# A change to a kernel

A Trainium2 kernel in raw Bass. Each change is traced through the code before it is run; then its result is given, and at the end why.

## The inputs

The reference program's inputs, by name, type and shape:

~~~text
L0_attn_x: float32 [1, 2048, 128]
L0_attn_w_qkv: float32 [128, 16, 192]
L0_attn_b_qkv: float32 [16, 192]
L0_attn_w_out: float32 [16, 64, 128]
L0_attn_b_out: float32 [128]
L0_ffn_Wg: float32 [128, 8]
L0_ffn_bg: float32 [8]
L0_ffn_W1: float32 [8, 128, 512]
L0_ffn_b1: float32 [8, 512]
L0_ffn_W2: float32 [8, 512, 128]
L0_ffn_b2: float32 [8, 128]
L0_c: float32 [1, 128]
L0_wmod: float32 [128, 768]
~~~

## The kernel

This version passes the check below. Parts that the changes do not touch are left out, as marked.

~~~python
import math
from contextlib import ExitStack
import concourse.bass as bass
from concourse import mybir
F32 = mybir.dt.float32
F32R = mybir.dt.float32r
BF16 = mybir.dt.bfloat16
F16 = mybir.dt.float16
ALU = mybir.AluOpType
ACT = mybir.ActivationFunctionType
AX = mybir.AxisListType
P = 128
T = 2048
D = 128
H = 16
DH = 64
NT = T // P
TB = 512
NB = T // TB
TPB = TB // P
E = 8
HID = 512
HC = HID // P
EPS = 1e-5
QKW = 256
NEXT = 4
KA = DH + NEXT
KM = KA + 1
VW = DH + 1
NP = 6
LOW_LEAD = 1
LEAD = 3
SHIFT = math.log(32.0)
CREDIT = 64
STEPS = []
for _b in range(NB):
    for _kt in range(TPB * (_b + 1)):
        _d = max(0, _kt - TPB * _b)
        STEPS.append((_b, _kt, TB * _b + P * _d, TB - P * _d))
NS = len(STEPS)
BLOCK_END = [max(n for n, s in enumerate(STEPS) if s[0] == b) + 1 for b in range(NB)]
CHUNKS = []
for _qt in range(NT):
    for _k0 in range(0, P * (_qt + 1), TB):
        _n = min(TB, P * (_qt + 1) - _k0)
        CHUNKS.append((_qt, _k0, _n, _k0 + _n == P * (_qt + 1)))
NC = len(CHUNKS)
PROJ_AT = [1, 5, 8, 11]
TO_ROPE, TO_SUM, TO_HIGH, TO_LOW = 1, 2, 4, 5
SPLIT_AT = 20
MAX_FROM, MAX_TO = 9, 31
FINAL_AT = MAX_TO
LOW_BY = [int(j % 2 == 1 if j < 12 else j < MAX_TO) for j in range(NS)]
LOW_DONE = [LOW_BY[:_j + 1].count(LOW_BY[_j]) for _j in range(NS)]
LOW_ALL = [LOW_BY.count(0), LOW_BY.count(1)]
CHUNKS_AT = [[] for _ in range(NS)]
for _c in range(NC):
    CHUNKS_AT[MAX_FROM + _c * (MAX_TO - MAX_FROM) // NC].append(_c)
class Head:
    def __init__(self, pair, par):
        self.pair, self.par = pair, par
    def plus(self, n):
        k = self.par + n
        return Head(self.pair + k // 2, k % 2)
    def count(self, per, k):
        return self.pair * (2 * per) + (self.par * per + k + CREDIT)
    def turns(self, per):
        return self.pair * per + (per + CREDIT)
def wait(engine, semaphore, value):
    if not isinstance(value, int) or value > CREDIT:
        engine.wait_ge(semaphore, value)
def build(nc, x, c_col, wmod, cossin, ext, consts, wqk, bqk, wv, bv, wout, bout,
          wg, bg, w1, b1, w2, b2, out):
    ctx = ExitStack()
    with ctx:
        def sb(name, shape, dt):
            return ctx.enter_context(nc.sbuf_tensor(name, shape, dt))
        def ps(name):
            return ctx.enter_context(nc.psum_tensor(name, [P, 2, TB], F32))
        def sem(name):
            return ctx.enter_context(nc.semaphore(name))
        v_dram = nc.dram_tensor("v_scratch", [H, P, NT, 2, DH], F16).ap()
        att_dram = nc.dram_tensor("att_scratch", [T, H * DH], F32).ap()
        ext_dram = nc.dram_tensor("alibi_scratch", [H, 2, NEXT, T], F32R).ap()
        wt_dram = nc.dram_tensor("router_scratch", [E, T], F32).ap()
        psS, psM, psV, psJ = ps("psS"), ps("psM"), ps("psV"), ps("psJ")
        xt = sb("xt", [P, NT, D], F32)
        hTh = sb("hTh", [P, T], F32R)
        hTl = sb("hTl", [P, T], F32R)
        Kx = sb("Kx", [P, 2, T], F32R)
        Qx = sb("Qx", [P, 2, T], F32R)
        Kl = sb("Kl", [P, 2, T], F32R)
        Ql = sb("Ql", [P, 2, T], F32R)
        qk_parts = [sb("qk_parts_0", [P, 2, T], F32R), sb("qk_parts_1", [P, 2, T], F32R)]
        qk = sb("qk", [P, T], F32)
        rope_sin = sb("rope_sin", [P, 2, TB], F32)
        prob = sb("prob", [P, NP, TB], F32)
        cs = sb("cs", [P, 2, T], F32)
        wf = sb("wf", [P, 2, QKW], F32)
        wh = sb("wh", [P, 2, QKW], F32R)
        wl = sb("wl", [P, 2, QKW], F32R)
        bqk_sb = sb("bqk_sb", [P, 2, H], F32)
        v16 = sb("v16", [P, 2, NT, 2 * VW], F16)
        prob_hi = sb("prob_hi", [P, NP, TB], F16)
        prob_lo = sb("prob_lo", [P, NP, TB], F16)
        vscale = sb("vscale", [P, 4], F32)
        att = sb("att", [P, 2, NT, DH], F32)
        eye = sb("eye", [P, P], F32)
        eye16 = sb("eye16", [P, P], BF16)
        maskq = sb("maskq", [P, P], BF16)
        maskk = sb("maskk", [P, P], BF16)
        ones = sb("ones", [P, P], F32)
        mxp = sb("mxp", [P, NT, NB], F32)
        mx = sb("mx", [P, NT], F32)
        negm = sb("negm", [NT, P], F32R)
        rden = sb("rden", [P, TPB], F32)
        ccol = sb("ccol", [P, 4], F32)
        modc = sb("modc", [P, 8], F32)
        ga = sb("ga", [P, D], F32)
        stats = sb("stats", [P, NT, 6], F32)
        mv = sb("mv", [P, NT, 2], F32)
        rstd = sb("rstd", [P, NT], F32)
        brow = sb("brow", [1, 2, D], F32)
        bvc = sb("bvc", [P, 8], F32)
        wg_sb = sb("wg_sb", [P, E], F32)
        bg_sb = sb("bg_sb", [E, 2], F32)
        b1_sb = sb("b1_sb", [P, E * HC], F32)
        b2_sb = sb("b2_sb", [E, D], F32)
        wo_hi = sb("wo_hi", [P, 8 * D], F32R)
        wo_lo = sb("wo_lo", [P, 8 * D], F32R)
        qk_hi, qk_lo = qk_parts[0][:, 0, :], qk_parts[0][:, 1, :]
        stage = qk_parts[1][:].rearrange("p a b -> p (a b)").bitcast(F32)
        gtmp = prob[:, 4, 0:2 * D].rearrange("p (a b) -> p a b", b=D)
        x2 = prob[:, 5, 0:2 * D].rearrange("p (a b) -> p a b", b=D)
        xn2 = prob[:, 5, 2 * D:4 * D].rearrange("p (a b) -> p a b", b=D)
        masks = prob[:, 5, 0:2 * P].rearrange("p (a b) -> p a b", b=P)
        wo_f = stage[:, 0:8 * D]
        w_mod = prob[:, 0:2, :].rearrange("p a b -> p (a b)")[:, 0:6 * D]
        wv_f = att[:, 0, :, :].rearrange("p a b -> p (a b)")
        wv_abs = att[:, 1, :, :].rearrange("p a b -> p (a b)")
        k1h, k1l = (a[:].rearrange("p a b -> p (a b)") for a in (Kx, Qx))
        k2h, k2l = (a[:].rearrange("p a b -> p (a b)") for a in (Kl, Ql))
        w1_f = cs[:].rearrange("p a b -> p (a b)")
        w2_f = stage
        router = qk[0:E, :]
        h2 = prob[:, 0:NB, :].rearrange("p a b -> p (a b)")
        spread = [stage, cs[:].rearrange("p a b -> p (a b)")]
        acc, ctmp = rope_sin[:, 0, :], rope_sin[:, 1, :]
        gacc = att[:, 0, :, :].rearrange("p a b -> p (a b)")[:, 0:TB]
        s_ld = sem("setup_loaded")
        s_ld_tab = sem("tables_loaded")
        s_alibi = sem("alibi_rows_rounded")
        s_alibi_st = sem("alibi_rows_stored")
        s_ld_w1 = sem("expert_weights_1_loaded")
        s_ld_w2 = sem("expert_weights_2_loaded")
        s_v0 = sem("vector_setup_step")
        s_a0 = sem("scalar_setup_step")
        s_p0 = sem("tensor_setup_step")
        s_vproj = sem("value_tile_projected")
        s_vcopy_a = sem("value_tile_copied_by_scalar")
        s_vcopy_v = sem("value_tile_copied_by_vector")
        s_vst = [sem("value_tile_stored_0"), sem("value_tile_stored_1")]
        s_w = [sem("qk_weights_loaded_0"), sem("qk_weights_loaded_1")]
        s_v = [sem("values_loaded_0"), sem("values_loaded_1")]
        s_kx = [sem("high_operands_placed_0"), sem("high_operands_placed_1")]
        s_kq = [sem("low_operands_placed_0"), sem("low_operands_placed_1")]
        s_mrow = [sem("max_row_placed_0"), sem("max_row_placed_1")]
        s_att_st = [sem("attention_stored_0"), sem("attention_stored_1")]
        s_wh = sem("qk_weights_high")
        s_wl = sem("qk_weights_low")
        s_proj = sem("block_projected")
        s_rope = sem("rope_terms")
        s_qk = sem("rope_sum")
        s_hi = sem("qk_high_part")
        s_lo = sem("qk_low_part")
        s_mm = sem("max_chunk_scored")
        s_red = sem("max_chunk_reduced")
        s_m = sem("row_maxima")
        s_mt = sem("row_maxima_turned")
        s_neg = sem("row_maxima_negated")
        s_sc = sem("step_scored")
        s_exp = sem("step_exponentiated")
        s_pl = [sem("step_low_by_vector"), sem("step_low_by_gpsimd")]
        s_pv = sem("step_weighted")
        s_rden = sem("row_sums_inverted")
        s_att = sem("block_normalised")
        looped = [*s_w, *s_v, *s_kx, *s_kq, *s_mrow, *s_att_st, s_wh, s_wl, s_proj, s_rope, s_qk, s_hi, s_lo, s_mm, s_red, s_m, s_mt,
                  s_neg, s_sc, s_exp, *s_pl, s_pv, s_rden, s_att]
        s_at = [sem("attention_tile_loaded_0"), sem("attention_tile_loaded_1")]
        s_atT = sem("attention_tile_turned")
        s_ah = sem("attention_tile_high")
        s_al = sem("attention_tile_low")
        s_y = sem("tile_projected")
        s_x2 = sem("second_norm_step")
        s_xT = sem("normalised_tile_turned")
        s_sq = sem("tile_deviation")
        s_h2 = sem("modulated_tile")
        s_h2h = sem("modulated_block_high")
        s_h2l = sem("modulated_block_low")
        looped += [*s_at, s_atT, s_ah, s_al, s_y, s_x2, s_sq, s_xT, s_h2]
        s_z = sem("router_scored")
        s_ez = sem("router_exp")
        s_r = sem("router_step")
        s_wt_st = sem("router_weights_stored")
        s_wb = [sem("router_weights_spread_0"), sem("router_weights_spread_1")]
        s_fw = sem("expert_weights_split")
        s_fwh = sem("expert_weights_high")
        s_u = sem("hidden_scored")
        s_hf = sem("hidden_relu")
        s_hh = sem("hidden_high")
        s_hl = sem("hidden_low")
        s_dn = sem("hidden_consumed")
        s_o = sem("expert_biases")
        s_c = sem("expert_combined")
        s_yt = sem("output_turned")
        s_out = sem("output_tile")
        s_st = sem("output_stored")
        looped += [*s_wb, s_dn, s_u, s_hf, s_hh, s_hl, s_o, s_c, s_yt, s_out]
        block = ctx.enter_context(nc.Block())
        mark = {}
        ALL = {name: count * H + CREDIT for name, count in
               (("sc", NS), ("exp", NS), ("lo", NB), ("hi", NB), ("rope", 2 * NB), ("att", NB), ("neg", 1), ("pv", NS))}
        def slots(engine, slot):
            slot(Head(-1, 0), False, False, True)
            slot(Head(-1, 1), False, True, True)
            with engine.Fori(0, H // 2 - 1) as pair:
                slot(Head(pair, 0), True, True, True)
                slot(Head(pair, 1), True, True, True)
            slot(Head(H // 2 - 1, 0), True, True, False)
            slot(Head(H // 2 - 1, 1), True, False, False)
        def tiles(engine, step):
            step(Head(0, 0), True, False, False)
            step(Head(0, 1), True, True, False)
            with engine.Fori(1, NT // 2) as pair:
                step(Head(pair, 0), True, True, True)
                step(Head(pair, 1), True, True, True)
            step(Head(NT // 2, 0), False, True, True)
            step(Head(NT // 2, 1), False, False, True)
        def index(h):
            return h.pair * 2 + h.par
        def weights_low(engine, h, j):
            w = STEPS[j][3]
            wait(engine, s_exp, h.count(NS, j + 1))
            wait(engine, s_pv, h.count(NS, j + 1 - NP))
            engine.tensor_tensor(prob_lo[:, j % NP, 0:w], prob[:, j % NP, 0:w], prob_hi[:, j % NP, 0:w],
                                 ALU.subtract).then_inc(s_pl[LOW_BY[j]], 1)
        def hidden(buf, i):
            return buf[:, (i % 4) * TB:(i % 4 + 1) * TB]
        setup_loads = [
            (xt[:], x.rearrange("(n p) d -> p n d", p=P)), (ccol[:, 0:1], c_col), (w_mod, wmod),
            (eye[:], consts[:, 0, :]), (masks, consts[:, 1:3, :]), (wv_f, wv), (wo_f, wout), (bvc[:], bv), (brow[:, 0, :], bout),
            (bqk_sb[:], bqk), (wg_sb[:], wg), (bg_sb[:, 0:1], bg), (b1_sb[:], b1), (b2_sb[:], b2)]
        table_loads = [(stage[:, T:2 * T], ext.rearrange("h s r t -> (h s r) t")), (cs[:], cossin)]
        @block.vector
        def _(dve):
            n = [0]
            def link(ins, name=None):
                n[0] += 1
                ins.then_inc(s_v0, 1)
                dve.wait_ge(s_v0, n[0])
                if name:
                    mark[name] = n[0]
            link(dve.memset(ones[:], 1.0))
            link(dve.memset(mxp[:], -3.0e38))
            link(dve.memset(v16[:], 1.0))
            for par in range(2):
                link(dve.memset(Kx[64:96, par, :].bitcast(F32), 1.0), "ones")
            dve.wait_ge(s_ld, 16 * len(setup_loads))
            link(dve.tensor_copy(eye16[:], eye[:]))
            link(dve.tensor_copy(maskq[:], masks[:, 0, :]))
            link(dve.tensor_copy(maskk[:], masks[:, 1, :]))
            dve.wait_ge(s_a0, 1)
            link(dve.tensor_scalar(ccol[:, 2:3], ccol[:, 1:2], 1.0, None, ALU.add))
            link(dve.reciprocal(ccol[:, 3:4], ccol[:, 2:3]))
            link(dve.tensor_tensor(ccol[:, 1:2], ccol[:, 0:1], ccol[:, 3:4], ALU.mult))
            link(dve.tensor_scalar(gtmp[:, 0, :], ones[:], ccol[:, 1:2], None, ALU.mult), "silu")
            for t in range(NT):
                dve.bn_stats(stats[:, t, :], xt[:, t, :]).then_inc(s_v0, 1)
            n[0] += NT
            dve.wait_ge(s_v0, n[0])
            for t in range(NT):
                dve.bn_aggr(mv[:, t, :], stats[:, t, :]).then_inc(s_v0, 1)
            n[0] += NT
            dve.wait_ge(s_v0, n[0])
            link(dve.tensor_scalar(rstd[:], mv[:, :, 1], EPS, None, ALU.add), "var")
            dve.wait_ge(s_a0, 2)
            link(dve.reciprocal(rstd[:], rstd[:]))
            for t in range(NT):
                dve.tensor_scalar(qk[:, t * D:(t + 1) * D], xt[:, t, :], mv[:, t, 0:1], rstd[:, t:t + 1],
                                  ALU.subtract, ALU.mult).then_inc(s_v0, 1)
                n[0] += 1
                mark["xn", t] = n[0]
            dve.wait_ge(s_p0, 1)
            link(dve.tensor_copy(modc[:, 0:6], psJ[:, 0, 0:6]))
            link(dve.tensor_scalar(modc[:, 1:2], modc[:, 1:2], 1.0, None, ALU.add))
            link(dve.tensor_scalar(modc[:, 4:5], modc[:, 4:5], 1.0, None, ALU.add))
            link(dve.tensor_copy(ga[:], psJ[:, 1, 0:D]), "mod")
            for g, sg, mg in ((ga[:], gtmp[:, 0, :], gtmp[:, 1, :]),
                              (modc[:, 5:6], ccol[:, 2:3], ccol[:, 3:4])):
                link(dve.tensor_scalar(sg, g, 0.0, 2.0, ALU.is_ge, ALU.mult))
                link(dve.tensor_scalar(sg, sg, -1.0, None, ALU.add))
                link(dve.tensor_tensor(mg, g, sg, ALU.mult))
                link(dve.scalar_tensor_tensor(g, mg, 0.25, sg, ALU.max, ALU.mult))
            link(dve.tensor_scalar(bg_sb[:, 1:2], bg_sb[:, 0:1], -1.0, None, ALU.mult), "bg")
            for b in range(NB):
                dve.wait_ge(s_p0, 2 + b)
                if b >= 2:
                    dve.wait_ge(s_a0, b + 1)
                link(dve.tensor_scalar(rope_sin[:, b % 2, :], psS[:, b % 2, :], modc[:, 1:2], modc[:, 0:1],
                                       ALU.mult, ALU.add), ("hT", b))
                dve.wait_ge(s_a0, 3 + b)
                link(dve.tensor_tensor(hTl[:, b * TB:(b + 1) * TB], rope_sin[:, b % 2, :],
                                       hTh[:, b * TB:(b + 1) * TB], ALU.subtract), ("hTl", b))
            bound = ccol[:, 2:3]
            link(dve.tensor_scalar(ccol[:, 3:4], modc[:, 1:2], -1.0, None, ALU.mult))
            link(dve.tensor_tensor(bound, modc[:, 1:2], ccol[:, 3:4], ALU.max))
            link(dve.tensor_scalar(ccol[:, 3:4], modc[:, 0:1], -1.0, None, ALU.mult))
            link(dve.tensor_tensor(ccol[:, 3:4], modc[:, 0:1], ccol[:, 3:4], ALU.max))
            link(dve.scalar_tensor_tensor(bound, bound, math.sqrt(D), ccol[:, 3:4], ALU.mult, ALU.add))
            link(dve.tensor_scalar(gtmp[:, 0, :], ones[:], bound, None, ALU.mult))
            link(dve.scalar_tensor_tensor(wv_abs, wv_f, -1.0, wv_f, ALU.mult, ALU.max), "bound")
            dve.wait_ge(s_p0, 6)
            link(dve.tensor_reduce(vscale[:, 0:1], psM[:].rearrange("p a b -> p (a b)"), AX.X, ALU.max))
            link(dve.tensor_scalar(vscale[:, 1:2], vscale[:, 0:1], 1e-30, 2.0 ** -15, ALU.max, ALU.mult))
            link(dve.reciprocal(vscale[:, 2:3], vscale[:, 1:2]), "scale")
            dve.wait_ge(s_p0, 7)
            link(dve.tensor_tensor(brow[:, 1, :], psJ[0:1, 0, 0:D], brow[:, 0, :], ALU.add), "brow")
            link(dve.tensor_scalar(wo_f, wo_f, vscale[:, 1:2], None, ALU.mult), "wout")
            dve.wait_ge(s_a0, 7)
            link(dve.tensor_tensor(qk_lo[:, 0:H * DH], wv_f, qk_hi[:, 0:H * DH], ALU.subtract), "wvl")
            dve.wait_ge(s_a0, 8)
            link(dve.tensor_tensor(wo_lo[:], wo_f, wo_hi[:], ALU.subtract), "wol")
            for t in range(NT):
                k = t % 2
                dve.wait_ge(s_vcopy_a, t + 1)
                if t >= 2:
                    dve.wait_ge(s_vst[k], 32 * (t // 2))
                dve.scalar_tensor_tensor(prob_lo[:, 2 * k:2 * k + 2, :], (psV if k else psM)[:],
                                         vscale[:, 2:3], prob_hi[:, 2 * k:2 * k + 2, :], ALU.mult,
                                         ALU.subtract).then_inc(s_vcopy_v, 1)
            dve.wait_ge(s_ld_tab, 16 * len(table_loads))
            def rope(g, b):
                t = slice(b * TB, (b + 1) * TB)
                wait(dve, s_proj, g.count(NB, b + 1))
                wait(dve, s_lo, g.count(NB, b + 1 - NB))
                dve.scalar_tensor_tensor(qk[:, t], psJ[:, 0, :], bqk_sb[:, 0, bass.ds(index(g), 1)],
                                         cs[:, 0, t], ALU.add, ALU.mult).then_inc(s_rope, 1)
                wait(dve, s_qk, g.count(NB, b - 1))
                dve.scalar_tensor_tensor(rope_sin[:, b % 2, :], psJ[:, 1, :],
                                         bqk_sb[:, 1, bass.ds(index(g), 1)], cs[:, 1, t],
                                         ALU.add, ALU.mult).then_inc(s_rope, 1)
            def reduce_chunk(g, c):
                qt, k0, w, _ = CHUNKS[c]
                wait(dve, s_mm, g.count(NC, c + 1))
                if c == 0:
                    wait(dve, s_m, g.count(1, 0))
                dve.tensor_reduce(mxp[:, qt, k0 // TB:k0 // TB + 1], psM[:, c % 2, 0:w], AX.X,
                                  ALU.max).then_inc(s_red, 1)
            def maxima(g):
                wait(dve, s_red, g.count(NC, NC))
                dve.tensor_reduce(mx[:], mxp[:], AX.X, ALU.max).then_inc(s_m, 1)
                wait(dve, s_mt, g.count(1, 1))
                wait(dve, s_mrow[g.plus(-1).par], g.plus(-1).turns(16))
                dve.tensor_scalar(negm[:], psM[0:NT, 0, 0:P], -1.0, SHIFT, ALU.mult,
                                  ALU.add).then_inc(s_neg, 1)
            def normalise(h, b):
                wait(dve, s_pv, h.count(NS, BLOCK_END[b]))
                wait(dve, s_att, h.count(NB, b))
                vals = psV[:, b % 2, 0:TPB * VW].rearrange("p (t w) -> p t w", w=VW)
                dve.reciprocal(rden[:], vals[:, :, DH]).then_inc(s_rden, 1)
                wait(dve, s_rden, h.count(NB, b + 1))
                if b == 0:
                    wait(dve, s_att_st[h.par], h.plus(-2).turns(16))
                dve.tensor_tensor(att[:, h.par, b * TPB:(b + 1) * TPB, :], vals[:, :, 0:DH],
                                  rden[:].unsqueeze(2).to_broadcast([P, TPB, DH]),
                                  ALU.mult).then_inc(s_att, 1)
            def slot(h, attend, maximum, project):
                for j in range(NS):
                    if attend and j + LOW_LEAD < NS and LOW_BY[j + LOW_LEAD] == 0:
                        weights_low(dve, h, j + LOW_LEAD)
                    if attend and j - 1 in BLOCK_END:
                        normalise(h, BLOCK_END.index(j - 1))
                    if project and j - TO_ROPE in PROJ_AT:
                        rope(h.plus(2), PROJ_AT.index(j - TO_ROPE))
                    if maximum:
                        for c in CHUNKS_AT[j]:
                            reduce_chunk(h.plus(1), c)
                        if j == FINAL_AT:
                            maxima(h.plus(1))
                if maximum and LOW_LEAD:
                    weights_low(dve, h.plus(1), 0)
                if attend:
                    normalise(h, NB - 1)
            slots(dve, slot)
            def low_tile(t):
                k = t.par
                wait(dve, s_ah, t.count(1, 1))
                wait(dve, s_y, t.count(1, -1))
                dve.tensor_tensor(qk_lo[:, k * 1024:(k + 1) * 1024],
                                  (psM if k else psS)[:].rearrange("p a b -> p (a b)"),
                                  qk_hi[:, k * 1024:(k + 1) * 1024], ALU.subtract).then_inc(s_al, 1)
            def norm_tile(t):
                k = t.par
                step = [0]
                def then(ins, needed=True):
                    step[0] += 1
                    ins.then_inc(s_x2, 1)
                    if needed:
                        wait(dve, s_x2, t.count(8, step[0]))
                wait(dve, s_y, t.count(1, 1))
                xcur = xt[:, bass.ds(index(t), 1), :].rearrange("p a b -> p (a b)")
                then(dve.tensor_tensor(gtmp[:, k, :], psV[:, k, 0:D], ga[:], ALU.mult))
                then(dve.tensor_tensor(x2[:, k, :], gtmp[:, k, :], xcur, ALU.add))
                then(dve.bn_stats(stats[:, k, :], x2[:, k, :]))
                then(dve.tensor_scalar(xcur, x2[:, k, :], 1.0, None, ALU.mult), False)
                then(dve.bn_aggr(mv[:, k, :], stats[:, k, :]))
                then(dve.tensor_scalar(rstd[:, k:k + 1], mv[:, k, 1:2], EPS, None, ALU.add))
                wait(dve, s_sq, t.count(1, 1))
                then(dve.reciprocal(rstd[:, k:k + 1], rstd[:, k:k + 1]))
                wait(dve, s_xT, t.count(1, -1))
                dve.tensor_scalar(xn2[:, k, :], x2[:, k, :], mv[:, k, 0:1], rstd[:, k:k + 1],
                                  ALU.subtract, ALU.mult).then_inc(s_x2, 1)
            def modulate_tile(t):
                wait(dve, s_xT, t.count(1, 1))
                dve.tensor_scalar(h2[:, bass.ds(index(t) * P, P)], psJ[:, t.par, 0:P], modc[:, 4:5],
                                  modc[:, 3:4], ALU.mult, ALU.add).then_inc(s_h2, 1)
            def tile_step(t, turn, project, modulate):
                if turn:
                    low_tile(t)
                if project:
                    norm_tile(t.plus(-1))
                if modulate:
                    modulate_tile(t.plus(-2))
            tiles(dve, tile_step)
            for b in range(NB):
                t = slice(b * TB, (b + 1) * TB)
                dve.wait_ge(s_ez, b + 1)
                dve.tensor_scalar(router[:, t], router[:, t], 1.0, None, ALU.add).then_inc(s_r, 1)
                dve.wait_ge(s_r, 3 * b + 1)
                dve.reciprocal(router[:, t], router[:, t]).then_inc(s_r, 1)
                dve.wait_ge(s_r, 3 * b + 2)
                dve.scalar_tensor_tensor(router[:, t], router[:, t], 0.5, router[:, t], ALU.is_gt,
                                         ALU.mult).then_inc(s_r, 1)
            def hidden_low(tb, i):
                wait(dve, s_hf, tb.count(E * HC, i + 1))
                wait(dve, s_hh, tb.count(E * HC, i + 1))
                wait(dve, s_dn, tb.count(E * HC, i - 3))
                dve.tensor_tensor(hidden(qk_lo, i), prob[:, i % 4, :], hidden(qk_hi, i),
                                  ALU.subtract).then_inc(s_hl, 1)
            def combine(tb, e):
                wait(dve, s_dn, tb.count(E * HC, HC * (e + 1)))
                wait(dve, s_c, tb.count(2 * E + 2, 2 * e + 1))
                dve.tensor_tensor(ctmp, psV[:, (e + 1) % 2, :], spread[tb.par][:, e * TB:(e + 1) * TB],
                                  ALU.mult).then_inc(s_c, 1)
                wait(dve, s_c, tb.count(2 * E + 2, 2 * e + 2))
                dve.tensor_tensor(acc, acc, ctmp, ALU.add).then_inc(s_c, 1)
            with dve.Fori(0, NB // 2) as pair:
                for k in range(2):
                    tb = Head(pair, k)
                    wait(dve, s_o, tb.count(1, 1))
                    wait(dve, s_c, tb.count(2 * E + 2, 0))
                    dve.tensor_copy(acc, psV[:, 0, :]).then_inc(s_c, 1)
                    for i in range(E * HC):
                        hidden_low(tb, i)
                        if i == 6:
                            wait(dve, s_wb[k], tb.turns(16))
                        if i >= 6 and (i - 6) % HC == 0:
                            combine(tb, (i - 6) // HC)
                    combine(tb, E - 1)
                    wait(dve, s_c, tb.count(2 * E + 2, 2 * E + 1))
                    wait(dve, s_yt, tb.count(1, 0))
                    dve.tensor_scalar(gacc, acc, modc[:, 5:6], None, ALU.mult).then_inc(s_c, 1)
                    wait(dve, s_yt, tb.count(1, 1))
                    xb = xt[:, bass.ds(index(tb) * TPB, TPB), :].rearrange("p a b -> p (a b)")
                    dve.tensor_tensor(xb, psJ[:, k, :], xb, ALU.add).then_inc(s_out, 1)
        @block.scalar
        def _(act):
            act.wait_ge(s_ld, 16 * len(setup_loads))
            act.activation(ccol[:, 1:2], ccol[:, 0:1], ACT.Exp, scale=-1.0).then_inc(s_a0, 1)
            act.wait_ge(s_ld_tab, 16 * len(table_loads))
            act.copy(Kl[:, 0, :], stage[:, T:2 * T]).then_inc(s_alibi, 1)
            act.wait_ge(s_v0, mark["var"])
            act.activation(rstd[:], rstd[:], ACT.Sqrt).then_inc(s_a0, 1)
            for b in range(NB):
                act.wait_ge(s_v0, mark["hT", b])
                act.copy(hTh[:, b * TB:(b + 1) * TB], rope_sin[:, b % 2, :]).then_inc(s_a0, 1)
            act.copy(qk_hi[:, 0:H * DH], wv_f).then_inc(s_a0, 1)
            act.wait_ge(s_v0, mark["wout"])
            act.copy(wo_hi[:], wo_f).then_inc(s_a0, 1)
            for t in range(NT):
                act.wait_ge(s_vproj, t + 1)
                k = t % 2
                if t >= 2:
                    act.wait_ge(s_vst[k], 32 * (t // 2))
                act.activation(prob_hi[:, 2 * k:2 * k + 2, :], (psV if k else psM)[:], ACT.Copy,
                               scale=vscale[:, 2:3]).then_inc(s_vcopy_a, 1)
            for par in range(2):
                act.wait_ge(s_vst[par], 32 * NT // 2)
            def weights_high(g):
                wait(act, s_w[g.par], g.turns(16))
                wait(act, s_proj, g.count(NB, -NB))
                act.copy(wh[:, g.par, :], wf[:, g.par, :]).then_inc(s_wh, 1)
            def high(g, b):
                t = slice(b * TB, (b + 1) * TB)
                wait(act, s_qk, g.count(NB, b + 1))
                if b == 0:
                    wait(act, s_kx[g.par], g.plus(-2).turns(64))
                    wait(act, s_kq[g.par], g.plus(-2).turns(64))
                act.copy(qk_parts[g.par][:, 0, t], qk[:, t]).then_inc(s_hi, 1)
            def exponentiate(h, j):
                w = STEPS[j][3]
                wait(act, s_sc, h.count(NS, j + 1))
                wait(act, s_pv, h.count(NS, j + 1 - NP))
                act.activation(prob[:, j % NP, 0:w], psS[:, j % 2, 0:w], ACT.Exp)
                act.activation(prob_hi[:, j % NP, 0:w], psS[:, j % 2, 0:w], ACT.Exp).then_inc(s_exp, 1)
            def slot(h, attend, maximum, project):
                for j in range(NS):
                    if attend:
                        exponentiate(h, j)
                    if project and j == SPLIT_AT:
                        weights_high(h.plus(3))
                    if project and j - TO_HIGH in PROJ_AT:
                        high(h.plus(2), PROJ_AT.index(j - TO_HIGH))
            weights_high(Head(0, 0))
            slots(act, slot)
            act.wait_ge(s_sc, ALL["sc"])
            act.wait_ge(s_ld_w1, 16)
            act.copy(k1h, w1_f).then_inc(s_fwh, 1)
            act.wait_ge(s_ld_w2, 16)
            act.copy(k2h, w2_f).then_inc(s_fwh, 1)
            def tile_step(t, turn, project, modulate):
                if turn:
                    k = t.par
                    wait(act, s_atT, t.count(1, 1))
                    wait(act, s_y, t.count(1, -1))
                    act.copy(qk_hi[:, k * 1024:(k + 1) * 1024],
                             (psM if k else psS)[:].rearrange("p a b -> p (a b)")).then_inc(s_ah, 1)
                if project:
                    n = t.plus(-1)
                    wait(act, s_x2, n.count(8, 6))
                    act.activation(rstd[:, n.par:n.par + 1], rstd[:, n.par:n.par + 1],
                                   ACT.Sqrt).then_inc(s_sq, 1)
            tiles(act, tile_step)
            act.wait_ge(s_h2, NT + CREDIT)
            for b in range(NB):
                act.copy(hTh[:, b * TB:(b + 1) * TB], h2[:, b * TB:(b + 1) * TB]).then_inc(s_h2h, 1)
                act.wait_ge(s_z, b + 1)
                act.activation(router[:, b * TB:(b + 1) * TB], psJ[0:E, b % 2, :], ACT.Exp,
                               bias=bg_sb[:, 1:2], scale=-1.0).then_inc(s_ez, 1)
            with act.Fori(0, NB // 2) as pair:
                for k in range(2):
                    tb = Head(pair, k)
                    for i in range(E * HC):
                        u = (psS, psM)[i % 4 // 2][:, i % 2, :]
                        wait(act, s_u, tb.count(E * HC, i + 1))
                        wait(act, s_hl, tb.count(E * HC, i - 3))
                        act.activation(prob[:, i % 4, :], u, ACT.Relu,
                                       bias=b1_sb[:, i:i + 1]).then_inc(s_hf, 1)
                        wait(act, s_dn, tb.count(E * HC, i - 3))
                        act.activation(hidden(qk_hi, i), u, ACT.Relu,
                                       bias=b1_sb[:, i:i + 1]).then_inc(s_hh, 1)
        @block.gpsimd
        def _(pool):
            pool.wait_ge(s_vproj, NT)
            def projection_weights_low(g):
                wait(pool, s_wh, g.count(1, 1))
                wait(pool, s_w[g.par], g.turns(16))
                wait(pool, s_proj, g.count(NB, -NB))
                pool.tensor_tensor(wl[:, g.par, :], wf[:, g.par, :], wh[:, g.par, :],
                                   ALU.subtract).then_inc(s_wl, 1)
            def sum_block(g, b):
                t = slice(b * TB, (b + 1) * TB)
                wait(pool, s_rope, g.count(2 * NB, 2 * b + 2))
                pool.tensor_tensor(qk[:, t], qk[:, t], rope_sin[:, b % 2, :], ALU.add).then_inc(s_qk, 1)
            def low_block(g, b):
                t = slice(b * TB, (b + 1) * TB)
                wait(pool, s_hi, g.count(NB, b + 1))
                if b == 0:
                    wait(pool, s_kx[g.par], g.plus(-2).turns(64))
                    wait(pool, s_kq[g.par], g.plus(-2).turns(64))
                pool.tensor_tensor(qk_parts[g.par][:, 1, t], qk[:, t], qk_parts[g.par][:, 0, t], ALU.subtract).then_inc(s_lo, 1)
            def slot(h, attend, maximum, project):
                for j in range(NS):
                    if attend and LOW_BY[j]:
                        weights_low(pool, h, j)
                    if project and j == SPLIT_AT:
                        projection_weights_low(h.plus(3))
                    if project and j - TO_SUM in PROJ_AT:
                        sum_block(h.plus(2), PROJ_AT.index(j - TO_SUM))
                    if project and j - TO_LOW in PROJ_AT:
                        low_block(h.plus(2), PROJ_AT.index(j - TO_LOW))
            projection_weights_low(Head(0, 0))
            slots(pool, slot)
            pool.wait_ge(s_fwh, 1)
            pool.wait_ge(s_ld_w1, 16)
            pool.tensor_tensor(k1l, w1_f, k1h, ALU.subtract).then_inc(s_fw, 1)
            pool.wait_ge(s_fwh, 2)
            pool.wait_ge(s_ld_w2, 16)
            pool.tensor_tensor(k2l, w2_f, k2h, ALU.subtract).then_inc(s_fw, 1)
            for b in range(NB):
                t = slice(b * TB, (b + 1) * TB)
                pool.wait_ge(s_h2h, b + 1)
                pool.tensor_tensor(hTl[:, t], h2[:, t], hTh[:, t], ALU.subtract).then_inc(s_h2l, 1)
        @block.tensor
        def _(pe):
            pe.wait_ge(s_ld, 16 * len(setup_loads))
            pe.wait_ge(s_v0, mark["silu"])
            for k in range(6):
                pe.matmul(psJ[:, 0, k:k + 1], w_mod[:, k * D:(k + 1) * D], ccol[:, 1:2],
                          start=(k == 0), stop=True, skip_group_check=True)
            pe.matmul(psJ[:, 1, 0:D], gtmp[:, 0, :], w_mod[:, 2 * D:3 * D],
                      start=True, stop=True).then_inc(s_p0, 1)
            for b in range(NB):
                if b >= 2:
                    pe.wait_ge(s_v0, mark["hT", b - 2])
                for t in range(TPB * b, TPB * (b + 1)):
                    pe.wait_ge(s_v0, mark["xn", t])
                    mm = pe.transpose(psS[:, b % 2, (t % TPB) * P:(t % TPB + 1) * P],
                                      qk[:, t * P:(t + 1) * P], eye[:])
                mm.then_inc(s_p0, 1)
            pe.wait_ge(s_v0, mark["bound"])
            for c in range(2):
                mm = pe.matmul(psM[:, c, :], gtmp[:, 0, :], wv_abs[:, c * TB:(c + 1) * TB],
                               start=True, stop=True)
            mm.then_inc(s_p0, 1)
            for c in range(8):
                mm = pe.matmul(psJ[0:1, 0, 0:D], bvc[:, c:c + 1], wo_f[:, c * D:(c + 1) * D],
                               start=(c == 0), stop=(c == 7))
            mm.then_inc(s_p0, 1)
            pe.wait_ge(s_v0, mark["wol"])
            for t in range(NT):
# ... lines 632 to 635 left out
                for c in range(2):
                    cc = slice(c * TB, (c + 1) * TB)
                    o = (psV if t % 2 else psM)[:, c, :]
                    pe.matmul(o, hTh[:, tt], qk_hi[:, cc], start=True, stop=False)
                    pe.matmul(o, hTh[:, tt], qk_lo[:, cc], start=False, stop=False)
# ... lines 641 to 645 left out
            def project(g, b):
                t = slice(b * TB, (b + 1) * TB)
                if b == 0:
                    wait(pe, s_wh, g.count(1, 1))
                    wait(pe, s_wl, g.count(1, 1))
                wait(pe, s_rope, g.count(2 * NB, 2 * b))
                for half in range(2):
                    o, c = psJ[:, half, :], slice(half * P, (half + 1) * P)
                    pe.matmul(o, wh[:, g.par, c], hTh[:, t], start=True, stop=False)
                    pe.matmul(o, wl[:, g.par, c], hTh[:, t], start=False, stop=False)
                    mm = pe.matmul(o, wh[:, g.par, c], hTl[:, t], start=False, stop=True)
                mm.then_inc(s_proj, 1)
            def max_chunk(g, c):
                qt, k0, w, diagonal = CHUNKS[c]
                if c == 0:
                    wait(pe, s_kx[g.par], g.turns(64))
                    wait(pe, s_neg, g.count(1, 0))
                wait(pe, s_red, g.count(NC, c - 1))
                mm = pe.matmul(psM[:, c % 2, 0:w], Qx[0:KA, g.par, qt * P:(qt + 1) * P],
                               Kx[0:KA, g.par, k0:k0 + w], start=True, stop=True)
                if diagonal:
                    mm = pe.matmul(psM[:, c % 2, w - P:w], eye16[:], maskq[:], start=False, stop=True,
                                   skip_group_check=True)
                mm.then_inc(s_mm, 1)
            def turn_maxima(g):
                wait(pe, s_m, g.count(1, 1))
                pe.transpose(psM[0:NT, 0, 0:P], mx[:], eye[:]).then_inc(s_mt, 1)
            def score(h, j, place_next=False):
                b, kt, q0, w = STEPS[j]
                k = slice(kt * P, (kt + 1) * P)
                if j == 0:
                    wait(pe, s_kq[h.par], h.turns(64))
                    wait(pe, s_mrow[h.par], h.turns(16))
                if j == NS - 1 and place_next:
                    wait(pe, s_lo, h.plus(2).count(NB, NB))
                wait(pe, s_exp, h.count(NS, j - 1))
                o = psS[:, j % 2, 0:w]
                pe.matmul(o, Kx[0:KM, h.par, k], Qx[0:KM, h.par, q0:q0 + w], start=True, stop=False)
                if kt >= TPB * b:
                    pe.matmul(psS[:, j % 2, 0:P], eye16[:], maskk[:], start=False, stop=False,
                              skip_group_check=True)
                mm = pe.matmul(o, Kl[:, h.par, k], Ql[:, h.par, q0:q0 + w], start=False, stop=True)
                mm.then_inc(s_sc, 1)
            def weigh(h, j):
# ... lines 690 to 692 left out
                if kt == 0:
                    wait(pe, s_att, h.count(NB, b - 1))
                wait(pe, s_pl[LOW_BY[j]], h.count(LOW_ALL[LOW_BY[j]], LOW_DONE[j]))
                first = (q0 - b * TB) // P
                for t in range(first, TPB):
                    c = slice((t - first) * P, (t - first + 1) * P)
                    hi, lo = prob_hi[:, j % NP, c], prob_lo[:, j % NP, c]
                    v = v16[:, h.par, kt, :]
                    o = psV[:, b % 2, t * VW:(t + 1) * VW]
# ... lines 702 to 708 left out
            def slot(h, attend, maximum, project_):
                for j in range(NS):
                    if attend:
                        if j + LEAD < NS:
                            score(h, j + LEAD, project_)
                        elif maximum:
                            score(h.plus(1), j + LEAD - NS)
                    if project_ and j in PROJ_AT:
                        project(h.plus(2), PROJ_AT.index(j))
                    if maximum:
                        for c in CHUNKS_AT[j]:
                            max_chunk(h.plus(1), c)
                    if attend:
                        weigh(h, j)
                    if maximum:
                        if j == FINAL_AT:
                            turn_maxima(h.plus(1))
                if maximum and not attend:
                    for j in range(LEAD):
                        score(h.plus(1), j)
            slots(pe, slot)
# ... lines 730 to 732 left out
            def turn_tile(t):
                k = t.par
                wait(pe, s_at[k], t.turns(16))
                wait(pe, s_al, t.count(1, -1))
                for c in range(8):
                    mm = pe.transpose((psM if k else psS)[:, c // 4, (c % 4) * P:(c % 4 + 1) * P],
                                      qk[:, k * 1024 + c * P:k * 1024 + (c + 1) * P], eye[:])
                mm.then_inc(s_atT, 1)
# ... lines 741 to 753 left out
            def turn_norm(t):
                wait(pe, s_x2, t.count(8, 8))
                wait(pe, s_h2, t.count(1, -1))
                pe.transpose(psJ[:, t.par, 0:P], xn2[:, t.par, :], eye[:]).then_inc(s_xT, 1)
            def tile_step(t, turn, project_, modulate):
                if turn:
                    turn_tile(t)
                if project_:
                    out_tile(t.plus(-1))
                if modulate:
                    turn_norm(t.plus(-2))
# ... lines 765 to 776 left out
            def hidden_scores(tb, i):
                t = bass.ds(index(tb) * TB, TB)
                w = slice(i * P, (i + 1) * P)
                o = (psS, psM)[i % 4 // 2][:, i % 2, :]
                wait(pe, s_hh, tb.count(E * HC, i - 3))
                pe.matmul(o, k1h[:, w], hTh[:, t], start=True, stop=False)
                pe.matmul(o, k1l[:, w], hTh[:, t], start=False, stop=False)
                pe.matmul(o, k1h[:, w], hTl[:, t], start=False, stop=True).then_inc(s_u, 1)
            def expert_out(tb, i):
                e, c = i // HC, i % HC
                w = slice(i * P, (i + 1) * P)
                o = psV[:, (e + 1) % 2, :]
                if c == 0:
                    wait(pe, s_c, tb.count(2 * E + 2, -4 if e == 0 else 1 if e == 1 else 2 * e - 2))
                wait(pe, s_hl, tb.count(E * HC, i + 1))
                pe.matmul(o, k2h[:, w], hidden(qk_hi, i), start=(c == 0), stop=False)
                pe.matmul(o, k2l[:, w], hidden(qk_hi, i), start=False, stop=False)
                mm = pe.matmul(o, k2h[:, w], hidden(qk_lo, i), start=False, stop=(c == HC - 1))
                mm.then_inc(s_dn, 1)
                return mm
# ... lines 797 to 813 left out
        def _(sp):
            def fixed(value):
                return value if isinstance(value, int) else sp.snap(value)
            for s in looped:
                sp.sem_inc(s, CREDIT)
# ... lines 819 to 825 left out
            for t in range(NT):
                sp.wait_ge(s_vcopy_a, t + 1)
                sp.wait_ge(s_vcopy_v, t + 1)
                k = t % 2
                for part, tile in enumerate((prob_hi, prob_lo)):
                    sp.dma_start(v_dram[:, :, t, part, :].rearrange("h p d -> p h d"),
                                 tile[:, 2 * k:2 * k + 2, :].rearrange("p a (h d) -> p (a h) d", d=DH)
# ... lines 833 to 837 left out
            def load_weights(g):
                n = fixed(index(g))
                wait(sp, s_wl, g.count(1, -1))
                sp.dma_start(wf[:, g.par, :], wqk[bass.ds(n, 1)].rearrange("a p c -> p (a c)")
                             ).then_inc(s_w[g.par], 16)
            def load_values(g):
                n = fixed(index(g))
                wait(sp, s_pv, g.count(NS, -NS))
                for part in range(2):
                    sp.dma_start(v16[:, g.par, :, part * VW:part * VW + DH],
                                 v_dram[bass.ds(n, 1), :, :, part, :].rearrange("a p t d -> p (a t) d")
                                 ).then_inc(s_v[g.par], 16)
            def place(g, attend):
                k = g.par
                n = fixed(index(g))
                if attend:
                    wait(sp, s_sc, g.count(NS, -NS))
                else:
                    wait(sp, s_lo, g.count(NB, NB))
                for rows, side in ((Kx, 0), (Qx, 1)):
# ... lines 858 to 864 left out
            def slot(h, attend, maximum, project):
                if project:
                    load_weights(h.plus(3))
                if maximum:
                    load_values(h.plus(1))
                    g = h.plus(1)
                    wait(sp, s_neg, g.count(1, 1))
                    sp.dma_start(Qx[KA:KM, g.par, :].bitcast(F32), negm[:].bitcast(F32)).then_inc(s_mrow[g.par], 16)
                if project:
                    place(h.plus(2), attend)
                if attend:
                    n = fixed(index(h) * DH)
                    wait(sp, s_att, h.count(NB, NB))
                    sp.dma_start(att_dram.rearrange("(n p) c -> p n c", p=P)[:, :, bass.ds(n, DH)],
                                 att[:, h.par, :, :]).then_inc(s_att_st[h.par], 16)
# ... lines 880 to 915 left out
def slopes():
    start = 2.0 ** (-8.0 / H)
    return [start * start ** i for i in range(H)]
def kernel(**inputs):
# ... lines 920 to 961 left out
    args = {k[3:]: nc.dram_tensor(k, v.shape, mybir.dt.from_np(v.dtype), kind="ExternalInput").ap()
            for k, v in arrays.items()}
    args["out"] = nc.dram_tensor("out", (T, D), F32, kind="ExternalOutput").ap()
# ... lines 965 to 968 left out
~~~

## The check

Each version is built for the chip and then run in the instruction-level simulator with its race detector on. The run must end, and the outputs must be finite and agree with the reference within bounds. A version can fail by a data race, a semaphore race, a deadlock, NaN or inf, wrong values, a read of memory that it has not written, or a refusal by the build. The simulator fills memory that was never written with NaN and refuses most reads of bytes that still belong to an earlier tile.

## Change 1, to the kernel above

~~~diff
--- before.py
+++ after.py
@@ -28,8 +28,8 @@
 KM = KA + 1
 VW = DH + 1
 NP = 6
-LOW_LEAD = 1
-LEAD = 3
+LOW_LEAD = 0
+LEAD = 4
 SHIFT = math.log(32.0)
 CREDIT = 64
 STEPS = []
~~~

### Trace

1. The hunk alters two constants. `LOW_LEAD` 1 to 0 moves the Vector engine's `weights_low` calls (prob, prob_hi, prob_lo, `s_pl[0]`). `LEAD` 3 to 4 moves the tensor engine's `score` calls (psS banks, Kx/Qx/Kl/Ql, `s_sc`, waits on `s_exp`, `s_kq`, `s_mrow`, `s_lo`). No shape or operand changes.

2. Constants by hand: NS = 4+8+12+16 = 40, BLOCK_END = [4,12,24,40]. LOW_BY is 0 for even j below 12 and for j = 31..39, otherwise 1.

3. Does `LOW_LEAD = 0` lose or duplicate a low part? The Vector loop now tests `LOW_BY[j] == 0` at j itself, so j = 0,2,..,10,31..39 are all issued in the attending slot. The trailing call `if maximum and LOW_LEAD` vanishes, and it used to supply exactly step 0 of the next head. Each head still gives 15 increments of `s_pl[0]`, in order, matching `LOW_DONE` and `LOW_ALL`.

4. Can psS be overwritten early? Only two slots exist, j%2. `score(h, j')` waits `s_exp >= count(j'-1)`, so steps through j'-2 are exponentiated. For j' = 4 that is steps 0..2, and slot 0 was last read by step 2. For j' = 39 it is through 37. For the next head's j' = 0 the count is -1, covering step 38 of slot 0. The increment sits on the second activation, after both reads on a FIFO queue. Closed at every distance of lead.

5. Do the six prob slots suffice? `exponentiate(j)` waits `s_pv` at j-5, so weigh(j-6) is finished, and weigh had waited for the low part that reads prob. `weights_low` carries the same `s_pv` wait for prob_lo. At tensor step j, score(j+4) needs exp(j+2), which needs weigh(j-4). That is earlier in the tensor queue, so there is no cycle.

6. First head: the slot `Head(-1,1)` now ends with scores 0..3. Score 2 needs exp 0, and score 3 needs exp 0 and 1. Those open the scalar engine's next slot, needing only scores 0 and 1 and `s_pv` counts below the credit. Then tensor j = 0 issues score 4, needing exp 2, and weigh 0 needs low 0, now issued by Vector at j = 0 before anything blocking there.

7. Does the scalar engine's `high` block an exp that the tensor engine now needs sooner?
 - High parts stand after exp 5, 9, 12 and 15.
 - High 0 needs project 0 at tensor step 1, behind score 5, needing exp 3.
 - High 1 needs project 1 at step 5, score 9, exp 7; ready.
 - High 2 needs project 2 at step 8, score 12, exp 10; it stands after exp 12.
 - High 3 needs project 3 at step 11, score 15, exp 13; it stands after exp 15.
 - Rope stands at Vector 2, 6, 9, 12; sums at pool 3, 7, 10, 13. Pool low 13 needs only exp 13. The earlier chunk reductions before rope 12 need tensor steps through 11 only.

8. Could the later Vector low part deadlock at the maxima? At j = 31 Vector issues low 31 and then `maxima`, which waits `s_mt`. The tensor engine turns maxima after weigh 31, which needs low 31; that is already issued. The last chunk index is 9+21 = 30, so all reductions come earlier. Low 32 is not required until weigh 32, after the turn.

9. Normalise calls at Vector 5, 13, 25 need weighs through 3, 11, 23. The final one now precedes the next head's low 0, and needs weigh 39, whose own wait is only for low 39. Weigh's printed wait at kt == 0 asks for block b-2, which each of these supplies before tensor steps 4, 12, 24 and the next head.

10. Head boundary: score(h+1,0) moves from tensor step 37 to 36. It waits `s_mrow`, whose DMA follows `s_neg` from step 31, and `s_kq`, placed by the preceding sync slot. Exp 38 needs weigh 32. Apart from `s_neg`, the sync queue reaches that row DMA after waits on work of earlier slots only.

11. Can placement now overtake readers? `place(h+2)` waits for all 40 scores of h; score 39 moves to step 35 but still waits `s_lo` for head h+2, finished from pool step 16. The next head's scores use the other parity. Parts of place and weigh are left out; no guess is made on them.

12. The last slot has `maximum` False, so scores stop at j+4 < 40 and the total stays 40 per head, matching `ALL["sc"]`. The riskiest new access is score(j+4) writing psS four steps ahead; `wait(pe, s_exp, h.count(NS, j - 1))` closes it. No fault was found, so a pass is forecast.

Verdict before the run: it passes the check (chance of passing: 95 in 100).

### Result

The version failed with a data race.

~~~text
RaceCondition: Single-core race (core 0)
WRITE(prob) without proper synchronization with prior op READ(prob) which is DVE instruction #239, but this WRITE is only synchronized with DVE instructions through #238.
Prior Instruction I-733 : DVE TensorTensor wait:S[step_weighted]>=R[DVE_tmp_730] out=[dt.float16@prob_lo_set:[[3072, 128], [1, 512]]] in=[dt.float32@prob_set:[[3072, 128], [1, 512]], dt.float16@prob_hi_set:[[3072, 128], [1, 512]]] op=AluOpType.subtract  update:S[step_low_by_vector]++1
Current Instruction I-2439 : ACT Activation wait:S[step_weighted]>=R[Activation_tmp_2399] out=[dt.float32@prob_set:[[3072, 128], [1, 512]]] in=[dt.float32@psS_set:[[1024, 128], [1, 512]], 0, 1, 0] func=ActivationFunctionType.Exp 
~~~

## Trying a fix

The scalar engine's `exponentiate` writes slot 0 of `prob` over the Vector engine's low part, DVE instruction #239, and is ordered only after #238. Step 5 of the trace counted slots only within one head. `NS` is 40 and `NP` is 6, so the slots restart: step 0 of a head reuses the slot of step 36 of the previous head, but `j + 1 - NP` asks only for weighs 0 to 34. At `LEAD = 3`, score(h+1,0) stood behind weigh 36 in the tensor queue, and weigh 36 waits for low 36. `LEAD = 4` issues that score before weigh 36 and removes the accidental cover. Steps 1 to 3 slip likewise, against steps 37 to 39. The first `NS % NP` = 4 steps need distance 4. Waiting there keeps both changed constants; `weights_low` carries the same count for `prob_lo` and is mended too.

~~~diff
--- before.py
+++ after.py
@@ -39,4 +39,5 @@
         STEPS.append((_b, _kt, TB * _b + P * _d, TB - P * _d))
 NS = len(STEPS)
+REUSE = [NS % NP if n < NS % NP else NP for n in range(NS)]
 BLOCK_END = [max(n for n, s in enumerate(STEPS) if s[0] == b) + 1 for b in range(NB)]
 CHUNKS = []
@@ -242,5 +243,5 @@
             w = STEPS[j][3]
             wait(engine, s_exp, h.count(NS, j + 1))
-            wait(engine, s_pv, h.count(NS, j + 1 - NP))
+            wait(engine, s_pv, h.count(NS, j + 1 - REUSE[j]))
             engine.tensor_tensor(prob_lo[:, j % NP, 0:w], prob[:, j % NP, 0:w], prob_hi[:, j % NP, 0:w],
                                  ALU.subtract).then_inc(s_pl[LOW_BY[j]], 1)
@@ -511,5 +512,5 @@
                 w = STEPS[j][3]
                 wait(act, s_sc, h.count(NS, j + 1))
-                wait(act, s_pv, h.count(NS, j + 1 - NP))
+                wait(act, s_pv, h.count(NS, j + 1 - REUSE[j]))
                 act.activation(prob[:, j % NP, 0:w], psS[:, j % 2, 0:w], ACT.Exp)
                 act.activation(prob_hi[:, j % NP, 0:w], psS[:, j % 2, 0:w], ACT.Exp).then_inc(s_exp, 1)
~~~

Steps 0 to 3 now wait for weighs 36 to 39 of the previous head, the last readers of their slots. The new risk is a cycle: score(h+1,2) at tensor step 38 needs exp 0 and thus weigh 36; score(h+1,3) at step 39 needs weigh 37; score 4 needs weigh 38. Each stands earlier in the queue. For the first head the counts stay below the credit. A second race hidden by this one in left-out lines remains possible. Chance of passing: 91 in 100.

The patched version passed the check.

The run confirms that the longer wait removes the race and brings no deadlock. It was not run on a chip. The patch cures the fault and keeps both constants, but gives up the lead of exponentials 0 to 3 over weighs 36 to 39. That `s_pv` rises once per weigh rests on left-out lines; in the printed code `ALL` counts it `NS` times a head. No run tested the `weights_low` hunk alone; its `s_exp` wait already implies that order. "the counts stay below the credit" is false for step 3, whose first-head count equals `CREDIT`, which is met too.

## Why change 1 failed

The deciding rule is ring arithmetic from the code: where the step count of a head is not a multiple of the ring size, the distance to a slot's last user is not the ring size in the first steps of the next head. Only the issue order of `LEAD = 3` protected these lines, not a wait of their own. The Trainium skill's overview says that engines run in parallel and synchronise only through semaphores, so a late Vector read on a chip could take the next head's values (not run).

The trace in hindsight. Step 5 is wrong: "`exponentiate(j)` waits `s_pv` at j-5, so weigh(j-6) is finished". It took j-6 for the slot's last user at every j, which fails for j = 0 to 3 of a head, where the waits reach weighs only through steps 34 to 37.

Step 2 had NS = 40, yet 40 % 6 = 4 was never formed. Step 4 did check psS over the boundary, where 40 is even. Step 10 moved score(h+1,0) from step 37 to 36 but asked only about its own waits, not which weigh it had stood behind. Setting `count(NS, j + 1 - NP)` at j = 0 beside `j % NP` would have shown the gap.

Step 12 named psS as riskiest, although prob, prob_hi and prob_lo share the uneven ring. In the failing version Pool's low 1 could likewise rewrite prob_lo slot 1 before weigh 37 had read it (not run). In the patched version the wait of exponential 1 for weigh 37 closes that too.

To carry over. When a lead across loop turns grows, recompute the last user of each ring slot at the boundary wherever the trip count is not a multiple of the ring size. Check whether its protection came from a wait or only from the old issue position.
